# A change to a kernel

A Trainium2 kernel in raw Bass. Each change is traced through the code before it is run; then its result is given, and at the end why.

## The inputs

From the reference program:

~~~python
kernel_name = 'mk_prb_d1_jaxref_r8_047af4'
~~~

The reference program's inputs, by name, type and shape:

~~~text
L0_attn_x: float32 [2, 1024, 128]
L0_attn_qkv_w: float32 [384, 128]
L0_attn_qkv_b: float32 [384]
L0_attn_out_w: float32 [128, 128]
L0_attn_out_b: float32 [128]
L0_ffn_ew: float32 [6, 3]
L0_ffn_act_w: float32 [6]
L0_ffn_We: float32 [20, 128, 128]
L0_ffn_be: float32 [20, 128]
L0_ffn_Wq: float32 [6, 128, 128]
L0_ffn_Wk: float32 [6, 128, 128]
L0_ffn_Wv: float32 [6, 128, 128]
L0_ffn_Wo: float32 [6, 128, 128]
L0_ffn_ln_g: float32 [128]
L0_ffn_ln_b: float32 [128]
~~~

## The kernel

This version passes the check below. Parts that the changes do not touch are left out, as marked.

~~~python
import concourse.bass as bass
from concourse import mybir
# ... lines 3 to 8 stand in the diff
D = 128
NB, S = 2, 1024
T = NB * S
TT = T // 128
TB = S // 128
CH = 512
NCH = S // CH
HA, DA = 16, 8
HB, DB = 8, 16
NODES, PREV = 6, 5
# ... lines 19 to 35 stand in the diff
        n = min(c + 1, PREV)
        out.append(((first + n - 1, first, first + n // 2), (c, c - n + 1, c - n + 1 + n // 2)))
        first += n
    return out
KEY_TILES = {"A": [[0], [1, 7], [2, 6], [3, 5], [4]], "B": [[j] for j in range(TB)]}
N_TILES = {kind: len(KEY_TILES[kind]) for kind in "AB"}
N_PROBS = {"A": 5, "B": 4}
MT_SLOT = {"A": 1, "B": 3}
def key_tiles(kind, i):
    out, at = [], 0
    for j in KEY_TILES[kind][i]:
        q0 = 128 * j if kind == "A" else 0
        out.append((j, at, q0))
        at += S - q0
    return out
def query_tiles(kind, i):
    if kind == "B":
        return [(i, 0, S)]
    return [(TB - 1 - j, at, at + S - q0) for j, at, q0 in key_tiles(kind, i)]
def width(kind, i):
    return query_tiles(kind, i)[-1][2]
def pieces(kind, i):
    return [(lo, min(lo + CH, width(kind, i))) for lo in range(0, width(kind, i), CH)]
def last_tile(kind, g):
    return [j for tiles in KEY_TILES[kind] for j in tiles if kind == "B" or 128 * j < GQ * (g + 1)][-1]
# ... lines 61 to 72 left out
KINDS = ["A0", "AL", "AZ", "B0", "BL", "BE", "T"]
# ... lines 74 to 95 left out
class Count:
    def __init__(self, **per):
        self.per = {k: per.get(k, 0) for k in KINDS}
    def before(self, kind, r):
        n = sum(self.per[x] * TIMES[x] for x in KINDS[:KINDS.index(kind)])
        return n + r * self.per[kind] if TIMES[kind] > 1 and self.per[kind] else n
    def after(self, kind, r):
        return self.before(kind, r) + self.per[kind]
def pieces_before(kind, k):
    return sum(N_PIECES[kind_at(kind, u, 2)] for u in range(k) if kind_at(kind, u, 2))
def steps_before(kind, k, lag):
    return sum(N_TILES[kind_at(kind, u, lag)] for u in range(k) if kind_at(kind, u, lag))
PHASES = Count(A0=1, AL=1, AZ=1, B0=1, BL=1, BE=1)
PIECES = Count(**{k: pieces_before(k, STEPS[k]) for k in KINDS})
MAXIMA = Count(**{k: steps_before(k, UP, 0) for k in KINDS if k != "T"})
ADDED = Count(**{k: steps_before(k, STEPS[k], 2) for k in KINDS})
PREPS = Count(AZ=1, B0=1, BL=1)
PREP_STEPS = Count(**{k: len(EXTRA[k]) for k in ("AZ", "B0", "BL")})
NODE_PHASES = Count(BL=1)
NORMS = Count(B0=NB, BL=1, BE=1, T=1)
# ... lines 116 to 122 stand in the diff
    return ADDED.before(kind, r) + steps_before(kind, k + 3, 2)
def piece_no(kind, k, j):
    which = kind_at(kind, k, 2)
    return pieces_before(kind, k) + sum(len(pieces(which, t)) for t in range(j))
def prep_no(kind, what, w):
    return [v for _, v in sorted(EXTRA[kind].items())].index((what, w)) + 1
def dual_attention_kernel(nc, x, w_qk, w_va, w_oa, b_a, out_b, cos, sin, ew, act_w, we_t, we_q,
                          be, wq, wk, wv, wo, ln_g, ln_b, out):
    ctx = ExitStack()
    with ctx:
        def sb(name, shape, dt=F32):
            return ctx.enter_context(nc.sbuf_tensor(name, shape, dt))
        def pb(name, shape, dt=F32):
# ... lines 136 to 151 stand in the diff
        vtok_b = sb("vtok_b", [128, NB * TB * D])
        comp = sb("comp", [128, NODES * 5 * D])
        cur = sb("cur", [128, 4 * D])
        cur_bias = sb("cur_bias", [128, 3])
        bias_b = sb("bias_b", [128, NODES * 3])
        w_a = sb("w_a", [128, 6 * D])
        bias_a = sb("bias_a", [128, 5])
        ctx_a = sb("ctx_a", [128, T])
        table = sb("table", [128, 2 * S])
# ... lines 161 to 179 stand in the diff
        be_sb = sb("be_sb", [128, NODES * 3])
        vbias = sb("vbias", [128, NODES * 3])
        row_o = sb("row_o", [1, 128])
# ... lines 183 to 189 left out
        zeros = sb("zeros", [128, CH])
        fin = sb("fin", [128, T])
        raw_w = srcT[:, 2 * T:5 * T]
        we_t_sb = raw_w[:, 0:NODES * 3 * D]
        we_q_sb = raw_w[:, NODES * 3 * D:NODES * 4 * D]
        w4_sb = raw_w[:, NODES * 4 * D:NODES * 8 * D]
        xn = fin
        exps = {"B": probs, "A": probs + [rec_b]}
        s1 = [pb(f"s1_{n}", [128, S]) for n in range(2)]
        s2 = [pb(f"s2_{n}", [128, CH]) for n in range(2)]
# ... lines 200 to 212 stand in the diff
         xa_done, fin_ps, fin_sb, fin_stats, fin_pow, out_ready, stored) = [sem(n) for n in sems.split()]
        x_in = [sem(f"x_in{n}") for n in range(NB)]
        qk_in = [sem(f"qk_in{n}") for n in range(RING)]
        mrow_in = [sem(f"mrow_in{n}") for n in range(RING)]
        ctx_out = [sem(f"ctx_out{n}") for n in range(2)]
# ... lines 218 to 223 stand in the diff
                return
            eng.wait_ge(s, value)
        def walk(eng, phase):
            phase("A0", 0, 0, 0)
# ... lines 228 to 231 left out
            with eng.Fori(1, NODES) as c:
# ... lines 233 to 244 left out
        def _(sp):
            xt = x.rearrange("(t p) d -> p t d", p=128)
            def load_x(h):
                sp.dma_start(xtok[:, h * S:(h + 1) * S].rearrange("p (t d) -> p t d", d=D),
                             xt[:, h * TB:(h + 1) * TB, :]).then_inc(x_in[h], 16)
# ... lines 250 to 252 left out
            sp.dma_start(bias_a[:, :], b_a).then_inc(wa_in, 16)
# ... lines 254 to 262 left out
            sp.dma_start(we_q_sb.rearrange("p (n d) -> p n d", n=NODES),
                         we_q.rearrange("n p d -> p n d")).then_inc(wb_in, 16)
            for n, w in enumerate((wq, wk, wv, wo)):
                sp.dma_start(w4_sb[:, n * NODES * D:(n + 1) * NODES * D].rearrange("p (n d) -> p n d", n=NODES),
# ... lines 267 to 293 stand in the diff
                dims, slot = (DA, DB)[which == "B"], k % RING
# ... lines 295 to 305 stand in the diff
            def store(n):
                t0, tiles = FINISH[n]
                sp.wait_ge(out_ready, n + 1)
# ... lines 309 to 312 left out
            def read_before(kind, r, b, which_of, what):
                which, heads, width = ("A", HA, DA) if kind == "B0" else ("B", HB, DB)
                cols = heads * S // 128
                for n in which_of:
# ... lines 317 to 323 left out
                    dst = ctx_a[:, n * S:(n + 1) * S] if which == "A" else ctx_b
# ... lines 325 to 327 left out
            def spread_reciprocals(kind, r, b):
                which, heads, width = ("A", HA, DA) if kind == "B0" else ("B", HB, DB)
# ... lines 330 to 335 left out
                for n, batch in enumerate(norm_batches(kind, b)):
                    dst = table[:, n * S:(n + 1) * S] if which == "A" else rec_b[:, :]
                    src = rec_dram[which][bass.ds(batch, 1), :, :].rearrange("o h n -> (o h) n")
                    sp.dma_start(dst, src.unsqueeze(1).broadcast_to([heads, width, S])).then_inc(rec_in, 16)
            def phase(kind, r, c, b):
                ph = PHASES.before(kind, r)
                for k in range(STEPS[kind]):
# ... lines 343 to 350 left out
                    if k in READ_AT.get(kind, {}):
                        for s in ctx_out if k == 2 else ():
                            sp.wait_ge(s, 16 * (UP // 2) * ph)
                        sp.wait_ge(prep_ps, PREP_STEPS.before(kind, r))
                        if kind == "T":
                            sp.wait_ge(fin_ps, 2)
                        read_before(kind, r, b, READ_AT[kind][k], "sums")
                    if k == SPREAD_AT.get(kind):
# ... lines 359 to 373 stand in the diff
                        sp.dma_start(vsrc[:, :], srcT[:, bass.ds((c + 1) // 2 * T + b * S, S)]
                                     ).then_inc(vsrc_in, 16)
# ... lines 376 to 382 stand in the diff
                        store(0)
            walk(sp, phase)
            for n in range(1, len(FINISH)):
                store(n)
# ... lines 387 to 393 stand in the diff
            pl = nc.gpsimd
            pl.memset(ident[:, :], 0.0).then_inc(pool_const, 1)
            pl.memset(mask_q[:, :], 0.0).then_inc(pool_const, 1)
            pl.memset(mask_k[:, :], 0.0).then_inc(pool_const, 1)
            pool.wait_ge(pool_const, 3)
            pl.affine_select(out=ident[:, :], in_=ident[:, :], pattern=[[-1, 128]], compare_op=ALU.not_equal,
                             fill=1.0, base=0, channel_multiplier=1).then_inc(pool_const, 1)
            pl.memset(power[:, :], -0.5).then_inc(pool_const, 1)
            pool.wait_ge(pool_const, 5)
            pl.tensor_copy(ident_h[:, :], ident[:, :]).then_inc(pool_const, 1)
            for n in range(NB):
                pool.wait_ge(ln_stats, n + 1)
                pl.tensor_tensor(rstd[:, n * TB:(n + 1) * TB], rstd[:, n * TB:(n + 1) * TB],
                                 power[:, n * TB:(n + 1) * TB], ALU.pow).then_inc(ln_pow, 1)
            pl.affine_select(out=mask_q[:, :], in_=mask_q[:, :], pattern=[[-1, 128]], compare_op=ALU.is_ge,
                             fill=MASKED, base=0, channel_multiplier=1).then_inc(pool_const, 1)
            pl.affine_select(out=mask_k[:, :], in_=mask_k[:, :], pattern=[[1, 128]], compare_op=ALU.is_ge,
# ... lines 411 to 442 stand in the diff
                    u = UP * ph + k
                    if kind_at(kind, k, 1):
                        v, nm, mp = u - 1, neg_max[(k - 1) % 2], mparts[(k - 1) % 2]
                        pool.wait_ge(max_done, MAXIMA.before(kind, r) + (steps_before(kind, k, 0) if k else 0))
                        need(pool, mt_ready, v - 1)
                        pl.tensor_tensor(mp[:, 0:TB], nm[:, :], zeros[:, 0:TB], ALU.add).then_inc(max_parts, 1)
                        pool.wait_ge(max_parts, 4 * v + 1)
                        pl.tensor_tensor(mres[:, :], nm[:, :], mp[:, 0:TB], ALU.subtract).then_inc(max_parts, 1)
                        pool.wait_ge(max_parts, 4 * v + 2)
                        pl.tensor_tensor(mp[:, TB:2 * TB], mres[:, :], zeros[:, 0:TB], ALU.add).then_inc(max_parts, 1)
                        pool.wait_ge(max_parts, 4 * v + 3)
                        pl.tensor_tensor(mp[:, 2 * TB:3 * TB], mres[:, :], mp[:, TB:2 * TB],
                                         ALU.subtract).then_inc(max_parts, 1)
                    if kind != "T":
                        which = kind[0]
                        dims = (DA, DB)[which == "B"]
# ... lines 459 to 461 left out
                        if kind in ("A0", "AL") and k == 0:
                            pool.wait_ge(va_sb, TT // 4 if kind == "AL" else TB // 4)
                        if which == "B":
                            pool.wait_ge(v_ready, NCH * PREPS.before(kind, r))
                        src = (vtok_a, vtok_b)[which == "B"][:, :].rearrange("p (t d) -> p t d", d=D)
                        pl.tensor_copy(vs[k % RING][:, :, 0:dims],
                                       src[:, bass.ds(batch * TB, TB), bass.ds(head * dims, dims)]
                                       ).then_inc(vs_ready, 1)
                    if kind == "A0" and k == 0:
                        pool.wait_ge(bias_used, 4)
                        xt3 = xtok[:, :].rearrange("p (t d) -> p t d", d=D)
                        pl.tensor_tensor(xt3, xt3, lnb[:, :].unsqueeze(1).broadcast_to([128, TT, D]), ALU.add
# ... lines 474 to 480 stand in the diff
                        pool.wait_ge(bias_used, 2)
                        pl.tensor_copy(cur[:, 0:2 * D], comp[:, 0:2 * D]).then_inc(cur_ready, 1)
                        pl.tensor_copy(cur_bias[:, 0:2], bias_b[:, 0:2]).then_inc(cur_ready, 1)
                    if kind == "BL" and k == 0:
                        pool.wait_ge(mrow_sb, u - 1)
                        pl.tensor_tensor(cur[:, 0:2 * D], comp[:, bass.ds(c * 5 * D, 2 * D)], zeros[:, 0:2 * D],
                                         ALU.add).then_inc(cur_ready, 1)
                        pl.tensor_copy(cur[:, 2 * D:4 * D], comp[:, bass.ds(c * 5 * D - 2 * D, 2 * D)]
                                       ).then_inc(cur_ready, 1)
                        pl.tensor_copy(cur_bias[:, 0:2], bias_b[:, bass.ds(c * 3, 2)]).then_inc(cur_ready, 1)
                        pl.tensor_copy(cur_bias[:, 2:3], bias_b[:, bass.ds(c * 3 - 1, 1)]).then_inc(cur_ready, 1)
                    if kind == "T" and k == 0:
                        deviations(0)
                    if k == NORM_AT.get(kind):
                        pool.wait_ge(rec_in, 16 * NORMS.after(kind, r))
                        pool.wait_ge(ctx_in, 16 * (S // GQ) * NORMS.after(kind, r))
                        if kind == "B0":
                            for n in range(NB):
                                pl.tensor_tensor(ctx_a[:, n * S:(n + 1) * S], ctx_a[:, n * S:(n + 1) * S],
                                                 table[:, n * S:(n + 1) * S], ALU.mult).then_inc(ctx_ready, 1)
                        else:
# ... lines 502 to 516 stand in the diff
        @block.scalar
        def _(act):
            def transposed(g):
                act.wait_ge(xt_ps, g + 1)
# ... lines 521 to 531 stand in the diff
            def products(n):
                for w in range(3):
                    act.wait_ge(comp_ps, n + 1)
                    nc.scalar.activation(comp[:, (5 * n + w) * D:(5 * n + w + 1) * D],
                                         half[n % 4][:, w * D:(w + 1) * D], ACT.Copy,
                                         scale=ewb[:, 3 * n + w:3 * n + w + 1]).then_inc(comp_sb, 1)
            transposed(0)
            transposed(1)
            for n in range(2 * NCH):
                high_part(n)
# ... lines 542 to 548 stand in the diff
            for g in range(TB // 4):
                values_a(g)
            for n in range(2, NODES):
                products(n)
            def phase(kind, r, c, b):
                ph = PHASES.before(kind, r)
                for k in range(STEPS[kind]):
                    u = UP * ph + k
                    for i in range(TURNS[kind]):
                        if i == MT_SLOT[which_turns(kind)] + 1 and kind_at(kind, k, 1):
# ... lines 559 to 561 left out
                            nc.scalar.copy(mrows[(k - 1) % 2][:, :], misc_rows).then_inc(mrow_sb, 1)
                        which = kind_at(kind, k, 2)
                        j = step_at(kind, which, i)
                        if j is not None:
                            x0 = PIECES.before(kind, r) + piece_no(kind, k, j)
# ... lines 567 to 569 left out
                            for n, (lo, hi) in enumerate(pieces(which, j)):
                                bank = (piece_no(kind, k, j) + n) % 2
                                act.wait_ge(s2_ready, x0 + n + 1)
                                nc.scalar.activation(buf[:, lo:hi], s2[bank][:, 0:hi - lo], ACT.Exp,
                                                     scale=scale).then_inc(exp_done, 1)
                        if i == 0 and kind_at(kind, k, 3):
                            act.wait_ge(pv_done, added(kind, r, k - 3))
                            need(act, ctx_out[(k - 3) % 2], 16 * ((UP // 2) * ph + (k - 3) // 2))
# ... lines 578 to 585 stand in the diff
            def extra(kind, r, c, b, ph, what, w):
                preps = PREPS.before(kind, r)
                steps = PREP_STEPS.before(kind, r) + (prep_no(kind, what, w) if kind in PREPARES else 0)
                if what == "node":
                    act.wait_ge(prep_ps, steps)
                    act.wait_ge(cur_ready, CUR_FIRST + CUR_COPIES.after(kind, r))
                    nc.scalar.activation(srcT[:, bass.ds(c * T + b * S + w * CH, CH)], misc[:, :], ACT.Identity,
                                         bias=cur_bias[:, 2:3]).then_inc(node_ready, 1)
                elif what in ("q", "k"):
# ... lines 595 to 601 stand in the diff
                elif what == "v":
                    act.wait_ge(prep_ps, steps)
                    need(act, vs_ready, UP * ph)
                    nc.scalar.copy(vtok_b[:, bass.ds(b * TB * D + w * CH, CH)], misc[:, :]).then_inc(v_ready, 1)
                elif what == "va":
                    act.wait_ge(va_ps, w + 1)
                    nc.scalar.copy(vtok_a[:, w * CH:(w + 1) * CH], misc[:, :]).then_inc(va_sb, 1)
                elif what == "fin":
                    act.wait_ge(fin_ps, w + 1)
                    nc.scalar.copy(fin[:, w * CH:(w + 1) * CH], misc[:, :]).then_inc(fin_sb, 1)
            walk(act, phase)
            for w in range(NCH):
                act.wait_ge(fin_ps, NCH + w + 1)
                nc.scalar.copy(fin[:, S + w * CH:S + (w + 1) * CH], (misc, s2[0])[w][:, :]).then_inc(fin_sb, 1)
        @block.vector
        def _(dve):
            ve = nc.vector
            order = [0]
            def after(ins):
                order[0] += 1
                ins.then_inc(dve_order, 1)
                dve.wait_ge(dve_order, order[0])
            def moments(src, t0, tiles):
                for t in range(t0, t0 + tiles):
                    last = ve.bn_stats(stats[:, 6 * t:6 * t + 6], src[:, t * D:(t + 1) * D])
                after(last)
                for t in range(t0, t0 + tiles):
# ... lines 629 to 635 stand in the diff
                moments(xtok, n * TB, TB)
                ve.tensor_scalar_add(rstd[:, n * TB:(n + 1) * TB], mv[:, 2 * n * TB + 1:2 * (n + 1) * TB:2], EPS_A
                                     ).then_inc(ln_stats, 1)
            for t in range(TT):
                if t % TB == 0:
                    dve.wait_ge(ln_pow, t // TB + 1)
                ve.tensor_scalar(xn[:, t * D:(t + 1) * D], xtok[:, t * D:(t + 1) * D], mv[:, 2 * t:2 * t + 1],
                                 rstd[:, t:t + 1], ALU.subtract, ALU.mult).then_inc(xn_ready, 1)
            def turn(m, bank):
                n, h = m // 2, m % 2
# ... lines 646 to 658 stand in the diff
                for h in range(2):
# ... lines 660 to 667 stand in the diff
                                 actb[:, n:n + 1], None, ALU.mult)
                last = ve.tensor_scalar(comp[:, (5 * n + 4) * D:(5 * n + 5) * D], we_q_sb[:, n * D:(n + 1) * D],
                                        ewb[:, 3 * n:3 * n + 1], None, ALU.mult)
            last.then_inc(wo_ready, 1)
            def biases(w):
                dve.wait_ge(bias_ps, w + 1)
                if w == 0:
                    ve.tensor_tensor(vbias[:, :], misc[:, 0:3 * NODES], ewb[:, :], ALU.mult).then_inc(bias_used, 1)
                    dve.wait_ge(bias_used, 1)
# ... lines 677 to 679 left out
                elif w == 1:
                    ve.tensor_tensor(bias_b[:, 2:3 * NODES:3], misc[:, 0:NODES], bias_b[:, 2:3 * NODES:3],
                                     ALU.add).then_inc(bias_used, 1)
                elif w == 2:
                    ve.tensor_tensor(row_o[:, :], misc[0:1, 0:128], row_o[:, :], ALU.add)
                    ve.tensor_copy(row_n[:, :], misc[0:1, 128:256]).then_inc(bias_used, 1)
# ... lines 686 to 694 left out
            def finish(n):
                t0, tiles = FINISH[n]
                dve.wait_ge(fin_pow, n + 1)
                for t in range(t0, t0 + tiles):
                    last = ve.tensor_scalar(fin[:, t * D:(t + 1) * D], fin[:, t * D:(t + 1) * D], mv[:, 2 * t:2 * t + 1],
# ... lines 700 to 705 left out
            def phase(kind, r, c, b):
                ph = PHASES.before(kind, r)
# ... lines 708 to 710 left out
                for k in range(STEPS[kind]):
                    u = UP * ph + k
                    for i in range(TURNS[kind]):
                        if kind != "T":
# ... lines 715 to 718 left out
                            for t, lo, hi in query_tiles(kind[0], i):
                                last = ve.tensor_reduce(neg_max[k % 2][:, t:t + 1], s1[n % 2][:, lo:hi], AX.X,
# ... lines 721 to 749 left out
        def _(pe):
            te = nc.tensor
            def mm(dst, lhsT, rhs, start=True, stop=True):
                return te.matmul(dst, lhsT, rhs, start=start, stop=stop)
# ... lines 754 to 818 left out
            def context(which, u, i, k, exp_no):
# ... lines 820 to 823 left out
                for j, at, q0 in key_tiles(which, i):
                    for g in range(q0 // GQ, S // GQ):
                        lo, hi = max(g * GQ, q0), (g + 1) * GQ
                        last = te.matmul(cps[g * VW:(g + 1) * VW, lo - g * GQ:GQ], vs[k % RING][:, j, :],
# ... lines 828 to 831 left out
            def release(kind, r, what, w):
                preps = PREPS.before(kind, r)
# ... lines 834 to 852 left out
            def extra(kind, r, c, b, what, w):
# ... lines 854 to 860 left out
                elif what in ("q", "k"):
# ... lines 862 to 865 left out
                    at = (c // PREV if op else c) * T + b * S + w * CH
                    mm(misc[:, :], cur[:, op * D:(op + 1) * D], srcT[:, bass.ds(at, CH)]).then_inc(prep_ps, 1)
                elif what == "v":
                    pe.wait_ge(vsrc_in, 16 * PREPS.after(kind, r))
                    for t in range(4):
                        last = mm(misc[:, t * D:(t + 1) * D], vsrc[:, w * CH + t * 128:w * CH + (t + 1) * 128],
# ... lines 872 to 880 left out
                elif what == "xa":
                    pe.wait_ge(ctx_ready, NB)
                    for t in range(4):
                        last = mm(misc[:, t * D:(t + 1) * D], ctx_a[:, (4 * w + t) * 128:(4 * w + t + 1) * 128],
                                  w_a[:, 5 * D:6 * D])
                    last.then_inc(xa_ps, 1)
                else:
                    pe.wait_ge(ctx_ready, NORMS.after(kind, r))
                    last_node(0, w, misc, ("skip", "context"))
            def last_node(batch, w, bank, terms):
                at = (5 * (NODES - 1)) * D
                for t in range(4 * w, 4 * w + 4):
                    dst, tok = bank[:, t % 4 * D:(t % 4 + 1) * D], slice(t * 128, (t + 1) * 128)
                    src = (NODES - 1) * T + batch * S + t * 128
                    if "skip" in terms:
                        mm(dst, srcT[:, src:src + 128], comp[:, at + 4 * D:at + 5 * D],
                           start="context" in terms or t % 4 == 0, stop=False)
                        mm(dst, ones_row[:, :], row_n[:, :], start=False, stop=False)
                    if "context" in terms:
                        last = mm(dst, ctx_b[:, tok], comp[:, at + 3 * D:at + 4 * D], start=False,
# ... lines 901 to 906 stand in the diff
                    u = UP * ph + k
# ... lines 908 to 950 stand in the diff
                        elif j:
                            context(which, u - 2, j - 1, k - 2, PIECES.before(kind, r) + piece_no(kind, k, j))
                        if i == MT_SLOT[which_turns(kind)] and kind_at(kind, k, 1):
                            pe.wait_ge(max_parts, 4 * u)
                            bank_free(kind, r, k, i, False)
                            te.transpose(misc_rows, mparts[(k - 1) % 2][:, :], ident_h[:, :]).then_inc(mt_ready, 1)
# ... lines 957 to 960 left out
            pe.wait_ge(fin_sb, NCH)
# ... lines 962 to 1008 left out
~~~

## The check

Each version is built for the chip and then run in the instruction-level simulator with its race detector on. The run must end, and the outputs must be finite and agree with the reference within bounds. A version can fail by a data race, a semaphore race, a deadlock, NaN or inf, wrong values, a read of memory that it has not written, or a refusal by the build. The simulator fills memory that was never written with NaN and refuses most reads of bytes that still belong to an earlier tile. The race detector takes semaphore waits and drains, with what follows from them, as order. Queue order serves between TensorE's matmuls and transposes, except in the row-tile case below; on another engine it does not order a compute instruction's write after an earlier compute instruction's read, whatever the distance. It also counts as data races, when nothing orders them, two engines on one PSUM bank and 32-partition quadrant, reads included; two matmuls from different row tiles of one tiling mode into one bank and quadrant; and two Pool instructions in which different Q7 cores both read or both write the same 16 partitions, the cores being counted from each operand's start partition. A wait on an engine's compute instruction covers its earlier compute instructions. Most reads of SBUF or PSUM bytes last written under another tensor's name are refused, padding included.

## Change 1, to the kernel above

~~~diff
--- before.py
+++ after.py
@@ -3,6 +3,7 @@
 from contextlib import ExitStack
 F32 = mybir.dt.float32
 BF16 = mybir.dt.bfloat16
+FR = mybir.dt.float32r
 ACT = mybir.ActivationFunctionType
 ALU = mybir.AluOpType
 AX = mybir.AxisListType
@@ -19,17 +20,19 @@
 UP = 8
 RING = 4
 STAGES = 4
-KROW = 96
-MROW = KROW
-KALL = KROW + 3
+KROW = 48
+HALF = 64
+MROW = HALF + KROW
+KALL = MROW + 3
 GQ = 256
 VW = 32
 LROW = 16
 SCALE_A, SCALE_B = DA ** -0.5, DB ** -0.5
 EPS_A, EPS_B = 1e-5, 1e-6
 MASKED = -1e30
-Q_ROWS = [(0, 3, 1), (3, 6, 2), (4, 5, 1)]
-K_ROWS = [(2, 5, 1), (1, 6, 4), (0, 1, 1)]
+TERMS = 3
+Q_ROWS = [(0, 2, 1), (2, 3, 1)]
+K_ROWS = [(0, 3, 2), (1, 2, 1)]
 def edges():
     first, out = 0, []
     for c in range(NODES):
@@ -116,7 +119,7 @@
 CUR_COPIES = Count(BL=4)
 CUR_FIRST = 2
 FINISH = [(0, TB), (TB, TB // 2), (TB + TB // 2, TB // 2)]
-N_CONST = 10 + 2 * RING
+N_CONST = 17 + 2 * RING
 def added(kind, r, k):
     if k < -3:
         return ADDED.before(kind, r) - (N_TILES[kind_at(kind, 0, 3)] if kind_at(kind, 0, 3) else 0)
@@ -136,16 +139,16 @@
             return ctx.enter_context(nc.psum_tensor(name, shape, dt))
         def sem(name):
             return ctx.enter_context(nc.semaphore(name))
-        qk_dram = {"A": nc.dram_tensor("dram_qk_a", (2, 6, NB * HA * DA, S), BF16).ap(),
-                   "B": nc.dram_tensor("dram_qk_b", (2, 6, NB * HB * DB, S), BF16).ap()}
+        qk_dram = {"A": nc.dram_tensor("dram_qk_a", (2, TERMS, NB * HA * DA, S), F32).ap(),
+                   "B": nc.dram_tensor("dram_qk_b", (2, TERMS, NB * HB * DB, S), F32).ap()}
         raw_dram = {"A": nc.dram_tensor("dram_raw_a", (NB * HA, 128, GQ), F32).ap(),
                     "B": nc.dram_tensor("dram_raw_b", (NB * HB, 128, GQ), F32).ap()}
         rec_dram = {"A": nc.dram_tensor("dram_rec_a", (NB, HA, S), F32).ap(),
                     "B": nc.dram_tensor("dram_rec_b", (NB, HB, S), F32).ap()}
         srcT = sb("srcT", [128, NODES * T])
         xtok = sb("xtok", [128, TT * D])
-        qs = [sb(f"qs{s}", [128, S], BF16) for s in range(RING)]
-        ks = [sb(f"ks{s}", [128, S], BF16) for s in range(RING)]
+        qs = [sb(f"qs{s}", [128, S], FR) for s in range(RING)]
+        ks = [sb(f"ks{s}", [128, S], FR) for s in range(RING)]
         vs = [sb(f"vs{s}", [128, TB, VW]) for s in range(RING)]
         probs = [sb(f"probs{s}", [128, S]) for s in range(N_PROBS["B"])]
         vtok_a = sb("vtok_a", [128, TT * D])
@@ -161,19 +164,22 @@
         ctx_b = sb("ctx_b", [128, S])
         rec_b = sb("rec_b", [128, S])
         vsrc = sb("vsrc", [128, S])
+        rope = [vsrc[:, s * CH:(s + 1) * CH] for s in range(2)]
         full = [sb(f"full{s}", [128, CH]) for s in range(STAGES)]
-        parts = [sb(f"parts{s}", [128, 3, CH], BF16) for s in range(STAGES)]
+        high = [sb(f"high{s}", [128, CH], FR) for s in range(STAGES)]
         csb = [sb(f"csb{s}", [128, GQ]) for s in range(2)]
         neg_max = [sb(f"neg_max{s}", [128, TB]) for s in range(2)]
         mres = sb("mres", [128, TB])
         mparts = [sb(f"mparts{s}", [128, 3 * TB], BF16) for s in range(2)]
-        mrows = [sb(f"mrows{s}", [3 * TB, 128], BF16) for s in range(2)]
+        mrows = [sb(f"mrows{s}", [3 * TB, 128], FR) for s in range(2)]
         sums = sb("sums", [128, 4 * 64])
-        rope = [sb(f"rope{s}", [128, CH]) for s in range(2)]
         ident = sb("ident", [128, 128])
         ident_h = sb("ident_h", [128, 128], BF16)
         mask_q = sb("mask_q", [128, 128], BF16)
         mask_k = sb("mask_k", [128, 128], BF16)
+        swap_h = sb("swap_h", [128, 128], BF16)
+        swap_q = sb("swap_q", [128, 128], BF16)
+        swap_k = sb("swap_k", [128, 128], BF16)
         ones_row = sb("ones_row", [1, 128])
         ewb = sb("ewb", [128, NODES * 3])
         actb = sb("actb", [128, NODES])
@@ -200,13 +206,13 @@
         cps = pb("cps", [128, CH])
         misc = pb("misc", [128, CH])
         sems = ("wqk_in wa_in wb_in dve_const pool_const ln_stats ln_pow xn_ready xt_ps xt_sb dve_order rot_ps rot_done "
-                "rope_full rope_hi rope_res rope_mid a_low va_ps va_sb comp_ps comp_sb wo_ready bias_ps bias_used x_ready "
+                "rope_full rope_hi rope_low va_ps va_sb comp_ps comp_sb wo_ready bias_ps bias_used x_ready "
                 "cur_ready s1_ready max_done max_parts "
                 "mt_ready mrow_sb s2_ready exp_done pv_done ctx_sb vs_ready prep_ps prep_full parts_done v_ready "
                 "node_ready vsrc_in sums_in ctx_in rec_ready rec_out rec_in ctx_ready last_ctx xa_ps xa_done fin_ps fin_sb "
                 "fin_stats fin_pow out_ready stored")
         (wqk_in, wa_in, wb_in, dve_const, pool_const, ln_stats, ln_pow, xn_ready, xt_ps, xt_sb, dve_order, rot_ps, rot_done,
-         rope_full, rope_hi, rope_res, rope_mid, a_low, va_ps, va_sb, comp_ps, comp_sb, wo_ready, bias_ps,
+         rope_full, rope_hi, rope_low, va_ps, va_sb, comp_ps, comp_sb, wo_ready, bias_ps,
          bias_used, x_ready, cur_ready, s1_ready, max_done,
          max_parts, mt_ready, mrow_sb, s2_ready, exp_done, pv_done, ctx_sb, vs_ready, prep_ps, prep_full,
          parts_done, v_ready, node_ready, vsrc_in, sums_in, ctx_in, rec_ready, rec_out, rec_in, ctx_ready, last_ctx, xa_ps,
@@ -218,6 +224,7 @@
         written = sem("written")
         a_written = [sem(f"a_written{n}") for n in range(STAGES)]
         half = [s1[n // 2][:, n % 2 * CH:(n % 2 + 1) * CH] for n in range(4)]
+        low = [f[:, :].bitcast(FR) for f in full]
         misc_rows = misc[0:3 * TB, 0:64].bitcast(BF16)
         def need(eng, s, value):
             if isinstance(value, int) and value <= 0:
@@ -267,27 +274,27 @@
                              w.rearrange("n p d -> p n d")).then_inc(wb_in, 16)
             sp.dma_start(lng[:, :], ln_g.partition_broadcast(128)).then_inc(wb_in, 16)
             sp.dma_start(lnb[:, :], ln_b.partition_broadcast(128)).then_inc(wb_in, 16)
-            def write_parts(which, n, rows, op, w, done, parts_ready, only=(0, 1, 2)):
+            def write_parts(which, n, rows, op, w, done, parts_ready, only=(0, 1)):
                 for part in only:
                     lo, hi, step = (Q_ROWS, K_ROWS)[op][part]
                     groups = len(range(lo, hi, step))
                     sp.wait_ge(*parts_ready[part])
                     sp.dma_start(qk_dram[which][op, lo:hi:step, rows, w * CH:(w + 1) * CH
                                                 ].rearrange("r p s -> p r s"),
-                                 parts[n % STAGES][:, part:part + 1, :].broadcast_to([128, groups, CH])
+                                 (high[n % STAGES][:, :].bitcast(F32), full[n % STAGES][:, :])[part].unsqueeze(1
+                                 ).broadcast_to([128, groups, CH])
                                  ).then_inc(done, 16)
-            def write_a(n, only=(0, 1, 2)):
+            def write_a(n, only=(0, 1)):
                 b, w, op = n // (2 * NCH), n // 2 % NCH, n % 2
                 write_parts("A", n, slice(b * 128, (b + 1) * 128), op, w, a_written[n % STAGES],
-                            [(rope_hi, n + 1), (rope_mid, n + 1), (a_low, n + 1)], only)
+                            [(rope_hi, n + 1), (rope_low, n + 1)], only)
             for n in range(2 * NCH):
                 write_a(n, [0])
                 if n:
-                    write_a(n - 1, [2])
-                write_a(n, [1])
-            write_a(2 * NCH - 1, [2])
+                    write_a(n - 1, [1])
+            write_a(2 * NCH - 1, [1])
             for s in a_written:
-                sp.wait_ge(s, 3 * 16)
+                sp.wait_ge(s, 2 * 16)
             def load_unit(kind, r, k, b):
                 which = "B" if kind[0] == "B" or (kind, k) == ("AZ", UP) else "A"
                 row = 0 if (kind, k) == ("AZ", UP) else head_row(kind, r, k, b)
@@ -295,11 +302,12 @@
                 if k < UP:
                     need(sp, pv_done, added(kind, r, k - RING))
                 else:
-                    need(sp, written, 4 * 3 * 16 * PREPS.after(kind, r))
-                for op, dst in ((0, qs[slot]), (1, ks[slot])):
-                    sp.dma_start(dst[0:6 * dims, :],
-                                 qk_dram[which][op, :, bass.ds(row * dims, dims), :]
-                                 ).then_inc(qk_in[slot], 16)
+                    need(sp, written, 4 * 2 * 16 * PREPS.after(kind, r))
+                for first in (0, HALF):
+                    for op, dst in ((0, qs[slot]), (1, ks[slot])):
+                        sp.dma_start(dst[first:first + TERMS * dims, :].bitcast(F32),
+                                     qk_dram[which][op, :, bass.ds(row * dims, dims), :]
+                                     ).then_inc(qk_in[slot], 16)
             sp.wait_ge(dve_const, 3 * RING)
             sp.wait_ge(pool_const, N_CONST)
             load_unit("A0", 0, 0, 0)
@@ -359,15 +367,15 @@
                         spread_reciprocals(kind, r, b)
                     if kind_at(kind, k, 1):
                         sp.wait_ge(mrow_sb, u)
-                        sp.dma_start(qs[(k - 1) % RING][MROW:KALL, :].rearrange("a (i n) -> a i n", n=128),
-                                     mrows[(k - 1) % 2][:, :]).then_inc(mrow_in[(k - 1) % RING], 16)
+                        sp.dma_start(qs[(k - 1) % RING][MROW:KALL, :].bitcast(F32).rearrange("a (i n) -> a i n", n=128),
+                                     mrows[(k - 1) % 2][:, :].bitcast(F32)).then_inc(mrow_in[(k - 1) % RING], 16)
                     if k in READ_AT.get(kind, {}):
                         read_before(kind, r, b, READ_AT[kind][k], "contexts")
                     if kind == "A0" and 3 <= k < 3 + 2 * NCH:
                         write_a(2 * NCH + k - 3)
                     if kind == "A0" and k == UP - 1:
                         for s in a_written:
-                            sp.wait_ge(s, 2 * 3 * 16)
+                            sp.wait_ge(s, 2 * 2 * 16)
                     if kind in PREPARES and k == 5:
                         need(sp, node_ready, 2 * NODE_PHASES.after(kind, r))
                         need(sp, prep_ps, PREP_STEPS.before(kind, r))
@@ -376,7 +384,7 @@
                     for n in CUT_AT[kind].get(k, []):
                         g = 4 * PREPS.before(kind, r) + n
                         write_parts("B", n, bass.ds(b * 128, 128), n // 2, n % 2, written,
-                                    [(parts_done, 4 * g + 1), (parts_done, 4 * g + 3), (parts_done, 4 * g + 4)])
+                                    [(parts_done, 2 * g + 1), (parts_done, 2 * g + 2)])
                     if k == UP - 1 and kind not in ("BE", "T"):
                         load_unit(kind, r, UP, b)
                     if kind == "T" and k == 1:
@@ -387,7 +395,7 @@
             sp.wait_ge(stored, 16 * len(FINISH))
             for s in ctx_out:
                 sp.wait_ge(s, 16 * UP // 2 * (NB * HA // UP + NODES * NB))
-            sp.wait_ge(written, 4 * 3 * 16 * NODES * NB)
+            sp.wait_ge(written, 4 * 2 * 16 * NODES * NB)
             sp.wait_ge(rec_out, 16 * NORMS.after("T", 0))
         @block.gpsimd
         def _(pool):
@@ -411,32 +419,36 @@
                              fill=MASKED, base=0, channel_multiplier=-1).then_inc(pool_const, 1)
             pl.memset(ones_row[:, :], 1.0).then_inc(pool_const, 1)
             pl.memset(zeros[:, :], 0.0).then_inc(pool_const, 1)
+            for swapped in (swap_h, swap_q, swap_k):
+                pl.memset(swapped[:, :], 0.0).then_inc(pool_const, 1)
+            pool.wait_ge(pool_const, 13)
+            pl.affine_select(out=swap_h[:, :], in_=swap_h[:, :], pattern=[[-1, 128]], compare_op=ALU.not_equal,
+                             fill=1.0, base=HALF, channel_multiplier=1).then_inc(pool_const, 1)
+            pl.affine_select(out=swap_q[:, :], in_=swap_q[:, :], pattern=[[-1, 128]], compare_op=ALU.is_ge,
+                             fill=MASKED, base=HALF, channel_multiplier=1).then_inc(pool_const, 1)
+            pl.affine_select(out=swap_k[:, :], in_=swap_k[:, :], pattern=[[1, 128]], compare_op=ALU.is_ge,
+                             fill=MASKED, base=HALF, channel_multiplier=-1).then_inc(pool_const, 1)
+            pool.wait_ge(pool_const, 14)
+            pl.affine_select(out=swap_h[:, :], in_=swap_h[:, :], pattern=[[-1, 128]], compare_op=ALU.not_equal,
+                             fill=1.0, base=-HALF, channel_multiplier=1).then_inc(pool_const, 1)
             pool.wait_ge(dve_const, 3 * RING)
             for s in range(RING):
                 pl.memset(vs[s][:, :, LROW:LROW + 1], 1.0).then_inc(pool_const, 1)
             for s in range(RING):
                 pool.wait_ge(pool_const, N_CONST - RING + s)
-                pl.memset(ks[s][MROW:128, :], 1.0).then_inc(pool_const, 1)
+                pl.memset(ks[s][MROW - MROW % 32:128, :].bitcast(F32), 1.0).then_inc(pool_const, 1)
             pool.wait_ge(pool_const, N_CONST)
-            def low_part(n):
-                pool.wait_ge(rope_mid, n + 1)
-                pl.tensor_tensor(parts[n % STAGES][:, 2, :], full[n % STAGES][:, :], parts[n % STAGES][:, 1, :],
-                                 ALU.subtract).then_inc(a_low, 1)
             def deviations(n):
                 t0, tiles = FINISH[n]
                 pool.wait_ge(fin_stats, n + 1)
                 pl.tensor_tensor(rstd[:, t0:t0 + tiles], rstd[:, t0:t0 + tiles], power[:, t0:t0 + tiles], ALU.pow
                                  ).then_inc(fin_pow, 1)
-            def rest(n):
+            def low_part(n):
                 pool.wait_ge(rope_hi, n + 1)
-                pl.tensor_tensor(full[n % STAGES][:, :], full[n % STAGES][:, :], parts[n % STAGES][:, 0, :],
-                                 ALU.subtract).then_inc(rope_res, 1)
-            rest(0)
-            for n in range(1, 2 * NCH):
-                if n < 2 * NCH - 1:
-                    rest(n)
-                low_part(n - 1)
-            low_part(2 * NCH - 1)
+                pl.tensor_tensor(low[n % STAGES], full[n % STAGES][:, :], high[n % STAGES][:, :].bitcast(F32),
+                                 ALU.subtract).then_inc(rope_low, 1)
+            for n in range(2 * NCH - 1):
+                low_part(n)
             def phase(kind, r, c, b):
                 ph = PHASES.before(kind, r)
                 for k in range(STEPS[kind]):
@@ -474,7 +486,6 @@
                                          ).then_inc(x_ready, 1)
                     if kind == "A0" and 2 <= k < 2 + 2 * NCH:
                         n = 2 * NCH + k - 2
-                        rest(n)
                         low_part(n)
                     if kind == "A0" and k == UP - 1:
                         pool.wait_ge(comp_sb, 3 * NODES)
@@ -502,15 +513,12 @@
                             pl.tensor_tensor(ctx_b[:, :], ctx_b[:, :], rec_b[:, :], ALU.mult).then_inc(ctx_ready, 1)
                     for n in CUT_AT[kind].get(k, []):
                         g = 4 * PREPS.before(kind, r) + n
-                        f, p = full[n % STAGES], parts[n % STAGES]
+                        f, p = full[n % STAGES], high[n % STAGES]
                         pool.wait_ge(prep_full, g + 1)
-                        pl.tensor_tensor(p[:, 0, :], f[:, :], zeros[:, :], ALU.add).then_inc(parts_done, 1)
-                        pool.wait_ge(parts_done, 4 * g + 1)
-                        pl.tensor_tensor(f[:, :], f[:, :], p[:, 0, :], ALU.subtract).then_inc(parts_done, 1)
-                        pool.wait_ge(parts_done, 4 * g + 2)
-                        pl.tensor_tensor(p[:, 1, :], f[:, :], zeros[:, :], ALU.add).then_inc(parts_done, 1)
-                        pool.wait_ge(parts_done, 4 * g + 3)
-                        pl.tensor_tensor(p[:, 2, :], f[:, :], p[:, 1, :], ALU.subtract).then_inc(parts_done, 1)
+                        pl.tensor_tensor(p[:, :], f[:, :], zeros[:, :], ALU.add).then_inc(parts_done, 1)
+                        pool.wait_ge(parts_done, 2 * g + 1)
+                        pl.tensor_tensor(low[n % STAGES], f[:, :], p[:, :].bitcast(F32), ALU.subtract
+                                         ).then_inc(parts_done, 1)
             walk(pool, phase)
             for n in range(1, len(FINISH)):
                 deviations(n)
@@ -521,11 +529,8 @@
                 nc.scalar.copy(srcT[:, g * CH:(g + 1) * CH], half[g]).then_inc(xt_sb, 1)
             def high_part(n):
                 act.wait_ge(rope_full, n + 1)
-                need(act, a_written[n % STAGES], 3 * 16 * (n // STAGES))
-                nc.scalar.copy(parts[n % STAGES][:, 0, :], full[n % STAGES][:, :]).then_inc(rope_hi, 1)
-            def middle_part(n):
-                act.wait_ge(rope_res, n + 1)
-                nc.scalar.copy(parts[n % STAGES][:, 1, :], full[n % STAGES][:, :]).then_inc(rope_mid, 1)
+                need(act, a_written[n % STAGES], 2 * 16 * (n // STAGES))
+                nc.scalar.copy(high[n % STAGES][:, :], full[n % STAGES][:, :]).then_inc(rope_hi, 1)
             def values_a(g):
                 act.wait_ge(va_ps, g + 1)
                 nc.scalar.copy(vtok_a[:, g * CH:(g + 1) * CH], half[2 + g]).then_inc(va_sb, 1)
@@ -542,7 +547,6 @@
                 if n == 0:
                     transposed(2)
                     transposed(3)
-                middle_part(n)
             act.wait_ge(wb_in, 16 * 11)
             products(0)
             products(1)
@@ -578,8 +582,6 @@
                             nc.scalar.copy(csb[(k - 3) % 2][:, :], cps[:, 0:GQ]).then_inc(ctx_sb, 1)
                         if kind == "A0" and 2 <= k < 2 + 2 * NCH and i == 1:
                             high_part(2 * NCH + k - 2)
-                        if kind == "A0" and 2 <= k < 2 + 2 * NCH and i == 3:
-                            middle_part(2 * NCH + k - 2)
                         done = (k, i - 1) if i else (k - 1, TURNS[kind] - 1)
                         if done in EXTRA[kind]:
                             extra(kind, r, c, b, ph, *EXTRA[kind][done])
@@ -595,7 +597,7 @@
                     n = 2 * (what == "k") + w
                     act.wait_ge(prep_ps, steps)
                     act.wait_ge(cur_ready, CUR_FIRST + CUR_COPIES.after(kind, r))
-                    need(act, written, 4 * 3 * 16 * preps)
+                    need(act, written, 4 * 2 * 16 * preps)
                     bias = cur_bias[:, (what == "k"):(what == "k") + 1]
                     nc.scalar.activation(full[n % STAGES][:, :], misc[:, :], ACT.Identity, bias=bias
                                          ).then_inc(prep_full, 1)
@@ -629,7 +631,7 @@
                     last = ve.bn_aggr(mv[:, 2 * t:2 * t + 2], stats[:, 6 * t:6 * t + 6])
                 after(last)
             for s in range(RING):
-                for ring in (qs[s][:, :], ks[s][:, :], vs[s][:, :, :]):
+                for ring in (qs[s][:, :].bitcast(F32), ks[s][:, :].bitcast(F32), vs[s][:, :, :]):
                     ve.memset(ring, 0.0).then_inc(dve_const, 1)
             for n in range(NB):
                 dve.wait_ge(x_in[n], 16)
@@ -646,13 +648,13 @@
                 w, op = n // 2 % NCH, n % 2
                 dve.wait_ge(rot_ps, m + 1)
                 need(dve, rope_full, n)
-                ve.scalar_tensor_tensor(rope[h][:, :], bank[:, :], bias_a[:, 2 * op + h:2 * op + h + 1],
+                ve.scalar_tensor_tensor(rope[h], bank[:, :], bias_a[:, 2 * op + h:2 * op + h + 1],
                                         table[:, h * S + w * CH:h * S + (w + 1) * CH], ALU.add, ALU.mult
                                         ).then_inc(rot_done, 1)
                 if h:
                     dve.wait_ge(rot_done, m + 1)
-                    need(dve, a_low, n - STAGES + 1)
-                    ve.tensor_tensor(full[n % STAGES][:, :], rope[0][:, :], rope[1][:, :], ALU.add
+                    need(dve, a_written[n % STAGES], 2 * 16 * (n // STAGES))
+                    ve.tensor_tensor(full[n % STAGES][:, :], rope[0], rope[1], ALU.add
                                      ).then_inc(rope_full, 1)
             dve.wait_ge(wa_in, 16 * 6)
             for n in range(2 * NCH):
@@ -660,8 +662,8 @@
                     turn(2 * n + h, (s2[0], s2[1], cps, misc)[(2 * n + h) % 4])
             n = 2 * NCH - 1
             dve.wait_ge(rope_hi, n + 1)
-            ve.tensor_tensor(full[n % STAGES][:, :], full[n % STAGES][:, :], parts[n % STAGES][:, 0, :],
-                             ALU.subtract).then_inc(rope_res, 1)
+            ve.tensor_tensor(low[n % STAGES], full[n % STAGES][:, :], high[n % STAGES][:, :].bitcast(F32),
+                             ALU.subtract).then_inc(rope_low, 1)
             dve.wait_ge(wb_in, 16 * 11)
             for n in range(NODES):
                 ve.tensor_scalar(comp[:, (5 * n + 3) * D:(5 * n + 4) * D], w4_sb[:, (3 * NODES + n) * D:(3 * NODES + n + 1) * D],
@@ -901,6 +903,33 @@
                                   stop="skip" in terms or t % 4 == 3)
                 if "context" in terms:
                     last.then_inc(fin_ps, 1)
+            def query_pieces(kind, i):
+                cut = [(t, at, end, max(lo, at), min(hi, end))
+                       for t, at, end in query_tiles(kind[0], i) for lo, hi in pieces(kind[0], i)]
+                return [x for x in cut if x[3] < x[4]]
+            def scores_by_query(kind, k, bank, t, at, end, lo, hi):
+                q, ky = qs[k % RING], ks[k % RING]
+                diagonal = kind[0] == "A" and hi == end
+                last = mm(bank[:, lo:hi], q[0:KROW, t * 128:(t + 1) * 128], ky[0:KROW, lo - at:hi - at],
+                          stop=not diagonal)
+                if diagonal:
+                    mm(bank[:, end - 128:end], ident_h[0:HALF, :], mask_q[0:HALF, :], start=False, stop=False)
+                    last = mm(bank[:, end - 128:end], swap_h[0:HALF, :], swap_q[0:HALF, :], start=False)
+                return last
+            def scores_by_key(which, k, j, bank, lo, hi):
+                q, ky = qs[k % RING], ks[k % RING]
+                for t, at, q0 in key_tiles(which, j):
+                    first, end = max(lo, at), min(hi, at + S - q0)
+                    if first >= end:
+                        continue
+                    diagonal = which == "A" and first == at
+                    last = mm(bank[:, first - lo:end - lo], ky[HALF:KALL, t * 128:(t + 1) * 128],
+                              q[HALF:KALL, q0 + first - at:q0 + end - at], stop=not diagonal)
+                    if diagonal:
+                        to = bank[:, at - lo:at - lo + 128]
+                        mm(to, ident_h[HALF:128, :], mask_k[HALF:128, :], start=False, stop=False)
+                        last = mm(to, swap_h[HALF:128, :], swap_k[HALF:128, :], start=False)
+                return last
             def phase(kind, r, c, b):
                 ph = PHASES.before(kind, r)
                 for k in range(STEPS[kind]):
@@ -908,43 +937,24 @@
                     which = kind_at(kind, k, 2)
                     for i in range(TURNS[kind]):
                         j = step_at(kind, which, i)
-                        if j is not None:
-                            q, ky = qs[(k - 2) % RING], ks[(k - 2) % RING]
-                            if i == 0:
-                                pe.wait_ge(mrow_in[(k - 2) % RING], 16 * (2 * ph + (k - 2) // RING + 1))
-                            for n, (lo, hi) in enumerate(pieces(which, j)):
+                        by_key = pieces(which, j) if j is not None else []
+                        by_query = query_pieces(kind, i) if kind != "T" else []
+                        for n in range(max(len(by_key), len(by_query))):
+                            if n < len(by_query):
+                                if (i, n) == (0, 0):
+                                    pe.wait_ge(qk_in[k % RING], 64 * (2 * ph + k // RING + 1))
+                                tile = steps_before(kind, k, 0) + i
+                                if n == 0:
+                                    need(pe, max_done, MAXIMA.before(kind, r) + tile - 1)
+                                last = scores_by_query(kind, k, s1[tile % 2], *by_query[n])
+                                if n == len(by_query) - 1:
+                                    last.then_inc(s1_ready, 1)
+                            if n < len(by_key):
+                                if (j, n) == (0, 0):
+                                    pe.wait_ge(mrow_in[(k - 2) % RING], 16 * (2 * ph + (k - 2) // RING + 1))
                                 x0 = piece_no(kind, k, j) + n
-                                bank = s2[x0 % 2]
                                 need(pe, exp_done, PIECES.before(kind, r) + x0 - 1)
-                                for t, at, q0 in key_tiles(which, j):
-                                    first, end = max(lo, at), min(hi, at + S - q0)
-                                    if first >= end:
-                                        continue
-                                    diagonal = which == "A" and first == at
-                                    last = mm(bank[:, first - lo:end - lo], ky[0:KALL, t * 128:(t + 1) * 128],
-                                              q[0:KALL, q0 + first - at:q0 + end - at], stop=not diagonal)
-                                    if diagonal:
-                                        last = mm(bank[:, at - lo:at - lo + 128], ident_h[:, :], mask_k[:, :],
-                                                  start=False)
-                                last.then_inc(s2_ready, 1)
-                        if kind != "T":
-                            q, ky = qs[k % RING], ks[k % RING]
-                            if i == 0:
-                                pe.wait_ge(qk_in[k % RING], 32 * (2 * ph + k // RING + 1))
-                            n = steps_before(kind, k, 0) + i
-                            need(pe, max_done, MAXIMA.before(kind, r) + n - 1)
-                            for t, at, end in query_tiles(kind[0], i):
-                                for lo, hi in pieces(kind[0], i):
-                                    lo, hi = max(lo, at), min(hi, end)
-                                    if lo >= hi:
-                                        continue
-                                    diagonal = kind[0] == "A" and hi == end
-                                    last = mm(s1[n % 2][:, lo:hi], q[0:KROW, t * 128:(t + 1) * 128],
-                                              ky[0:KROW, lo - at:hi - at], stop=not diagonal)
-                                    if diagonal:
-                                        last = mm(s1[n % 2][:, end - 128:end], ident_h[:, :], mask_q[:, :],
-                                                  start=False)
-                            last.then_inc(s1_ready, 1)
+                                scores_by_key(which, k - 2, j, s2[x0 % 2], *by_key[n]).then_inc(s2_ready, 1)
                         if i == 0 and kind_at(kind, k, 3):
                             context(kind_at(kind, k, 3), u - 3, N_TILES[kind_at(kind, k, 3)] - 1, k - 3,
                                     PIECES.before(kind, r) + pieces_before(kind, k))
~~~

### Trace

1. The hunks, in order.
 - Constants: `FR` is added; `KROW=48`, `HALF=64`, `MROW=112`, `KALL=115`, `TERMS=3`; new `Q_ROWS`/`K_ROWS`; `N_CONST=17+2*RING`.
 - Buffers: `qk_dram` becomes F32 with 3 terms; `qs`, `ks`, `mrows` become FR; `rope` becomes two slices of `vsrc`; `high` replaces `parts`; `swap_h/q/k` are new; `low` is a view of `full`.
 - Semaphores: `rope_res`, `rope_mid`, `a_low` go; `rope_low` comes.
 - SP: two parts per write, `a_written` 32 per round, `written` 128 per preparation, four loads per unit, `mrows` moved through F32 views.
 - Pool: swap constants, `ks` memset from partition 96, `low_part` directly after `rope_hi`, `parts_done` two per cut.
 - ACT: `high_part` writes `high`; `middle_part` is removed.
 - DVE: `turn` waits on `a_written`; the tail writes `low` and increments `rope_low`.
 - PE: scores split into row halves and interleaved.

2. Terms. Query part 0 (high) goes to rows 0 and 1, part 1 (low) to row 2. Key part 0 goes to rows 0 and 2, part 1 to row 1. The products are high·high, high·low and low·high. Width is 24 rows for A and 48 for B, both within `KROW`. The dropped low·low term is tiny.

3. Constants on Pool. Increments: 3 memsets, `ident`, `power` (5), `ident_h` (6), two masks (8), `ones_row`, `zeros` (10), three swaps (13), three selects (16), one more select (17), then 4 + 4. The total is 25 = 17 + 2·4. The waits at 13 and 14 cover the memsets and the first `swap_h` select. The `ks` memset waits 21+s, and s is 0..3, so each follows the one before it.

4. Could the `ks` memset on rows 96 to 127 spoil key data? Rows 112 to 114 need ones. Rows 96 to 111 hold ones while A is loaded, since A fills only 64 to 87, but DVE zeroed `qs` there, so the product is 0. For B the load covers 64 to 111. SP waits `pool_const` for `N_CONST` before the first load.

5. Masks split by half. With rows p<64, `ident_h[0:HALF]` gives output row p the row p of `mask_q`. `swap_h` has a 1 at m=p+64, and `swap_q` keeps where 64+p−n≥0, which is the mask of row p+64. For p≥64, `swap_h` has its 1 at m=p−64, from the select with base −64, and `swap_k` keeps where 64+n−p≥0, that is n≥m. Both masks agree with the full versions.

6. Do row tiles meet in a PSUM bank? Query scores read rows 0 to 47 (masks 0 to 63) and write only `s1`. Key scores read rows 64 to 114 (masks 64 to 127) and write only `s2`. The PSUM page names different row tiles in one bank and quadrant as the collision; here each bank sees one row tile of this mode. Each accumulation group is finished before another group starts in that bank, so no `start` clears live bits.

7. Interleaving. A, i=1: query tiles are (6,0,896) and (0,896,1024), which cut into [0,512), [512,896), [896,1024); key pieces are two. The loop runs three trips, and `s1_ready` rises on the third. `qk_in` reaches 4·16=64 per unit, and the wait is 64·(2ph+k//4+1). Does taking that wait before the key pieces deadlock? For k≥4 the load needs `pv_done` through unit k−4, whose last context stands at PE step k−1, turn 0. The line that places most loads is left out, so the order of SP's loop is only partly visible; nothing printed closes a cycle.

8. `rope` on `vsrc`. The first DMA into `vsrc` comes in a `PREPARES` kind (AZ first). SP at `A0`, k=7 waits every `a_written` for 64, which follows `rope_low`, `rope_hi` and the last `rope_full`. The old reads are therefore done.

9. Reuse of `full`. For n=4, `turn` waits `a_written[0]` for 32, which is both stores of n=0. ACT waits the same before writing `high`. In the cuts, `written` rises 4·2·16 per preparation and `parts_done` 2 per cut; the waits 2g+1 and 2g+2 match. These counts close.

10. Who increments `rope_low`? Pool: `for n in range(2 * NCH - 1): low_part(n)` with NCH=2 gives n=0,1,2, three increments. DVE: with `n = 2 * NCH - 1` = 3, after `dve.wait_ge(rope_hi, n + 1)`, it does the fourth subtraction and also `.then_inc(rope_low, 1)`. Two engines feed one counter, and SP waits `(rope_low, n + 1)` for values 1, 2, 3, 4 as if the order were fixed.

11. Is DVE's increment ordered after Pool's three? DVE waits `rope_hi`≥4. ACT makes that in `high_part(3)`, which waits `rope_full`≥4 and `a_written[3]`, whose needed value is 3//4=0, so `need` returns at once. `rope_full` comes from DVE itself, which for n=3 needs only `rot_ps`, `rope_full` and another zero `a_written`. The chain never touches Pool's `rope_low`.

12. Did removed lines hold that order? Before, ACT ran `high_part(n)` and then `middle_part(n)` in each trip, and `middle_part(2)` waited `rope_res`≥3. So `rope_hi`=4 implied Pool's three `rest` increments, and DVE's increment of `rope_res` was necessarily the fourth. The diff removes `middle_part(n)` from that loop, and with it the only link from Pool back to ACT there.

13. By hand: `rope_hi` rises to 4 while Pool has finished `low_part(0)` and `low_part(1)`, so `rope_low`=2. Pool's `low_part(2)` needs only `rope_hi`≥3 and may still be running. DVE finishes n=3 and `rope_low`=3. SP, past `write_a(3, [0])` (`rope_hi`≥4), waits for 3 in `write_a(2, [1])` and goes on. The DMA then reads `full[2]` while Pool writes it. The wait for 3 can be met by Pool's third increment or by DVE's. The Trainium skill's overview says engines run in parallel and synchronise only through semaphores, so no queue supplies the missing order.

14. Remaining places, briefly. FR destinations are written by ACT, Pool and DVE directly, and DMAs use F32 views on both sides, so none of them casts; the DMA page allows casts only from GpSimd. Matmul pairs have like dtypes, and the partition starts 0 and 64 are quadrant starts. In SBUF, `qs` and `ks` add 16 KiB per partition while `parts` and `rope`, less `high`, give back 8; the total cannot be formed from the printed lines.

15. Weighing. The terms, masks, counts and PSUM banks hold. The fault is `rope_low`, incremented by Pool and DVE without order, while SP waits on intermediate values. It lies in the preamble, on every schedule, because the two increments are unordered whichever comes first. The overlap on `full[2]` is a data race that follows from that fault, so it ranks second. A build refusal over FR remains a smaller possibility. The forecast is a report of a semaphore race on `rope_low`.

Verdict before the run: it fails with a semaphore race (chance of passing: 6 in 100).

### Result

The version failed with a semaphore race.

~~~text
SemaphoreRace: DVE (I-5149) increments semaphore 115:rope_low from 3 to 4 and is not ordered after SP (I-77)'s wait for it >= 1, which can be met by Pool (I-1221) (incremented it to 1) and also by this update: on hardware the wait may pass after either.
~~~

## Trying a fix

Steps 10 to 12 found this. DVE's I-5149 (3 to 4) lacks order after both SP's I-77 wait for >= 1 and the counted Pool increment, I-1221. This repair puts DVE's increment behind Pool's three; waiting in DVE's tail keeps the work split and SP's counts.

~~~diff
--- before.py
+++ after.py
@@ -663,4 +663,5 @@
             n = 2 * NCH - 1
             dve.wait_ge(rope_hi, n + 1)
+            dve.wait_ge(rope_low, n)
             ve.tensor_tensor(low[n % STAGES], full[n % STAGES][:, :], high[n % STAGES][:, :].bitcast(F32),
                              ALU.subtract).then_inc(rope_low, 1)
~~~

DVE now waits for `rope_low` >= 3, which only Pool's first three increments can reach, so its own is the fourth. Pool's fifth follows `rope_hi` 5 and so `rope_full` 5, which DVE makes later. No cycle forms: Pool's three need only `rope_hi` up to 3. No memory or count changes. The remaining risk is a second fault hidden later, in the float32r scores, their accuracy or the interleaved PE loop; a pass is more likely. Chance of passing: 77 in 100.

The patched version passed the check.

The run confirms that `dve.wait_ge(rope_low, n)` cures the fault and that nothing behind it failed; the patched version was not run on a chip. DVE's last subtraction, and its work after it, can no longer overlap Pool's `low_part(2)`. The split and the counts stay. One phrase of the forecast is off: the increment behind `rope_hi` 5 is Pool's fourth and the counter's fifth.

## Why change 1 failed

The rule comes from the message: a wait must not be satisfiable by alternative, unordered increments. An increment that the wait did not count is safe behind the wait, or behind the increments that it counted. The starting kernel had that order over `rope_res`, through the deleted `middle_part`. On hardware the values can come out wrong: SP could store `full[2]` before Pool has subtracted `high[2]` from it (not run).

The trace in hindsight. The forecast was right, and by the real cause. Steps 10 to 12 decided it. Step 13 illustrated the fault with SP's wait for 3, while the message names the wait for 1; both are open to the same DVE update. The second fault, the overlap on `full[2]`, is absent from the patched version, since a count of 3 there means that Pool's n=2 subtraction is done. Step 11's list of what DVE needs omits DVE's own `rot_done` and the earlier wait on `wa_in`, which changes nothing. The PE lines behind `rot_ps` are left out, and the message bears the step out. Step 7's deadlock question rested on left-out SP lines, and step 8 on the unseen definition of `PREPARES`. The patched version keeps the FR operands, the buffers and the interleaved scores, so the build doubts of steps 14 and 15 and step 7's deadlock doubt are settled for the build and simulator.

To carry over. When one counter's increments are split between two engines and a wait takes an intermediate value, check that each increment which the wait does not count is ordered after the wait, or after the increments that it counts. A change that removes a stage with a wait can remove that order. Without it the wait can be met by the wrong increment.
